# A change to a kernel

A Trainium2 kernel in raw Bass. Each change is traced through the code before it is run; then its result is given, and at the end why.

## The reference

~~~python
import numpy as np
import jax
import jax.numpy as jnp
def _softmax(x, axis=-1):
    return jax.nn.softmax(x, axis=axis)
def _gelu(x):
    return jax.nn.gelu(x, approximate=True)
def _silu(x):
    return jax.nn.silu(x)
def _sigmoid(x):
    return jax.nn.sigmoid(x)
def _layernorm(x, axis=-1, eps=1e-05):
    m = jnp.mean(x, axis=axis, keepdims=True)
    v = jnp.var(x, axis=axis, keepdims=True)
    return (x - m) / jnp.sqrt(v + eps)
def _scatter_add(tgt, idx, src, axis=0):
    return tgt.at[idx].add(src)
def _segment_sum(src, seg, n):
    return jax.ops.segment_sum(src, seg, n)
kernel_name = 'mk_adj_resnorm_d1_adj_r2_64b2d9'
def setup_inputs(seed: int=0):
    np.random.seed(seed)
    _w = jnp.asarray
    def _rec_inputs():
        import jax
        import jax.numpy as jnp
        _gk = jax.random.key(seed)
        x = -0.0002928 + 1 * jax.random.normal(jax.random.fold_in(_gk, 1), (8192, 256), jnp.float32)
        _a = jax.random.bernoulli(jax.random.fold_in(_gk, 2), 0.000244141, (8192, 8192))
        _a = jnp.logical_or(_a, jnp.eye(8192, dtype=bool))
        _af = _a.astype(jnp.float32)
        _af = _af * jax.random.uniform(jax.random.fold_in(_gk, 3), (8192, 8192), jnp.float32, 0.05, 1)
        adj = _af
        return (x, adj)
    x, adj = _rec_inputs()
    def _L0_gnn_setup():
        import jax, jax.numpy as jnp
        import numpy as np
        def _bin_sign(v):
            return jnp.sign(v)
        def _bin_sign_z(v):
            return jnp.maximum(jnp.sign(v), 0.0)
        key = jax.random.key(seed)
        k1, k2, k3 = jax.random.split(key, 3)
        N, D_IN, D_OUT = (4096, 256, 256)
        x = jax.random.normal(k1, (N, D_IN), dtype=jnp.float32)
        support = jax.random.uniform(k2, (N, N), dtype=jnp.float32)
        weight = jax.random.normal(k3, (D_OUT, D_IN), dtype=jnp.float32)
        return {'x': x, 'support': support, 'weight': weight}
    _L0_gnn_all = _L0_gnn_setup()
    _L0_gnn_in = {k: v for k, v in _L0_gnn_all.items() if k in ('weight',)}
    del _L0_gnn_all
    return {'x': x, 'adj': adj, 'L0_gnn_weight': _L0_gnn_in['weight']}
def reference(x, adj, L0_gnn_weight):
    import jax
    import jax.numpy as jnp
    def _L0_gnn_ref(x, support, weight):
        import jax, jax.numpy as jnp
        import numpy as np
        def _bin_sign(v):
            return jnp.sign(v)
        def _bin_sign_z(v):
            return jnp.maximum(jnp.sign(v), 0.0)
        bw = _bin_sign(weight)
        ba = _bin_sign_z(x)
        xw = ba @ bw.T
        out = support @ xw
        return jax.nn.relu(out)
    x = _layernorm(x + _L0_gnn_ref(x, adj, L0_gnn_weight), axis=-1)
    return x
_drawn_inputs = setup_inputs
def setup_inputs(seed=0):
    import zlib
    import numpy as np
    out = dict(_drawn_inputs(seed))
    spreads = {}
    factors = {}
    for name, (base, spread) in spreads.items():
        noise = np.random.default_rng([zlib.crc32(name.encode()), seed]).standard_normal(out[name].shape)
        drawn = base * np.exp(spread * noise) if base else spread * noise
        out[name] = jnp.asarray(drawn.astype(out[name].dtype))
    for name, factor in factors.items():
        out[name] = (out[name] * factor).astype(out[name].dtype)
    return out
~~~

## The kernel

This version passes the check below. Lines that stand in the diff are not repeated here, as marked.

~~~python
import concourse.bass as bass
from concourse import mybir
from contextlib import ExitStack
P = 128
Q = 32
G = P // Q
BANK = 512
def build(nc, x, adj, w, out):
    f32, f32r, bf16 = mybir.dt.float32, mybir.dt.float32r, mybir.dt.bfloat16
    ALU = mybir.AluOpType
    ACT = mybir.ActivationFunctionType
    N, D = x.shape
    MB = BANK
# ... lines 14 to 66 stand in the diff
        def sb(name, shape, dt):
            return ctx.enter_context(nc.sbuf_tensor(name, shape, dt))
        def sem(name):
            return ctx.enter_context(nc.semaphore(name))
        with nc.sbuf_tensor("x_sb", [P, CH * KB, D], f32) as x_sb:
            pass
        xw = sb("xw", [P, CH * KB, D], f32r)
        raw = sb("raw", [P, SLOTS, NT * KG], f32)
        turned = sb("turned", [P, TP, UE], f32)
        hi = sb("hi", [P, RING, UE], f32r)
        lo = sb("lo", [P, RING, UE], f32r)
        rows = sb("rows", [P, MT, D], f32)
        relu = sb("relu", [P, DH, MB], f32)
        ident = sb("ident", [P, P], f32)
        ident_b = sb("ident_b", [P, P], bf16)
        stats = sb("stats", [P, MT, 6], f32)
        mv = sb("mv", [P, MT, 2], f32)
        std = sb("std", [P, MT], f32)
        rstd = sb("rstd", [P, MT], f32)
        shift = sb("shift", [P, MT], f32)
        eps = sb("eps", [P, 1], f32)
        flat = [t.rearrange("p a b -> p (a b)") for t in (relu[:], rows[:])]
        step_x = flat[0].bitcast(bf16).rearrange("p (s k d) -> p s k d", s=STEP_BUFS, k=GK)
        step_xT = flat[1].bitcast(bf16).rearrange("p (s k a n) -> p s k a n", s=2, k=GK, a=DH)
        w_sb, w_neg = (flat[1][:, i * DH * D:(i + 1) * DH * D].rearrange("p (a i) -> p a i", a=DH) for i in range(2))
        sign_w = sb("sign_w", [P, DH, D], bf16)
        sign_wT = sb("sign_wT", [P, DH, D], bf16)
        ps = ctx.enter_context(nc.psum_tensor("ps", [P, 8 * BANK], f32))
# ... lines 95 to 108 stand in the diff
        zeroed = sem("zeroed")
        idents_made = sem("idents_made")
        w_negs = sem("w_negs")
        signs_made = sem("signs_made")
        signs_turned = sem("signs_turned")
# ... lines 114 to 121 stand in the diff
        his_made = sem("his_made")
        p_los_made = sem("p_los_made")
        v_los_made = sem("v_los_made")
        units_used = sem("units_used")
        first_halves = sem("first_halves")
        relus_made = sem("relus_made")
        relus_turned = sem("relus_turned")
        sums_made = sem("sums_made")
        stats_made = sem("stats_made")
        mvs_made = sem("mvs_made")
        stds_made = sem("stds_made")
        rstds_made = sem("rstds_made")
        shifts_made = sem("shifts_made")
        blocks_done = sem("blocks_done")
# ... lines 136 to 210 stand in the diff
        def _(pool):
            pool.memset(ident[:], 0.0).then_inc(zeroed, 1)
            pool.memset(ident_b[:], 0.0).then_inc(zeroed, 1)
            pool.memset(eps[:], EPS).then_inc(idents_made, 1)
            pool.wait_ge(zeroed, 2)
# ... lines 216 to 309 stand in the diff
            dve.tensor_scalar(w_neg, w_sb, 0.0, None, ALU.is_lt).then_inc(w_negs, 1)
            dve.wait_ge(w_negs, 1)
# ... lines 312 to 371 stand in the diff
                    add_rows(whole)
                if u == 14:
                    for m in range(MT):
                        make_stats(b, m)
                if u == 15:
                    dve.wait_ge(stats_made, (b + 1) * MT)
                if u == 16:
                    for m in range(MT):
                        last = make_mv(m)
                    last.then_inc(mvs_made, 1)
                if u == 20:
# ... lines 383 to 433 stand in the diff
            last.then_inc(last_piece_done, 1)
        @block.tensor
        def _(pe):
            pe.wait_ge(idents_made, 3)
            pe.wait_ge(signs_made, 1)
            for a in range(DH):
# ... lines 440 to 490 stand in the diff
                        for k in range(UK):
                            for part in (hi, lo):
                                last = product(k, a, part)
                        if a == 0:
                            last.then_inc(first_halves, 1)
                else:
                    for k in range(UK):
                        for a in range(DH):
# ... lines 499 to 530 stand in the diff
    import numpy as _np
    import concourse.bacc as _bacc
    from concourse import mybir as _mybir
    from concourse.bass_utils import run_bass_kernel_spmd as _run
    nc = _bacc.Bacc("TRN2", target_bir_lowering=False, num_devices=1)
    arrays, args = {}, []
    for name in _INS:
        a = _np.ascontiguousarray(inputs[name])
        arrays[f"in_{name}_dram"] = a
        args.append(nc.dram_tensor(f"in_{name}_dram", a.shape, _mybir.dt.from_np(a.dtype), kind="ExternalInput").ap())
    for i, (shape, dtype) in enumerate(_OUTS):
        dt = _mybir.dt.from_np(_np.dtype(dtype))
        args.append(nc.dram_tensor(f"out_{i}_dram", shape, dt, kind="ExternalOutput").ap())
    build(nc, *args)
    r = _run(nc, [arrays], core_ids=[0])
    got = tuple(r.results[0][f"out_{i}_dram"] for i in range(len(_OUTS)))
    return got[0]
~~~

## The check

Each version is built for the chip and then run in the instruction-level simulator with its race detector on. The run must end, and the outputs must be finite and agree with the reference within bounds. A version can fail by a data race, a semaphore race, a deadlock, NaN or inf, wrong values, a read of memory that it has not written, or a refusal by the build. The simulator fills memory that was never written with NaN and refuses most reads of bytes that still belong to an earlier tile.

## Change 1, to the kernel above

~~~diff
--- before.py
+++ after.py
@@ -14,53 +14,43 @@
     NT = MB // Q
     MT = MB // P
     NBLK = N // MB
-    PAIRS = NBLK // 2
     DH = D // P
     SLOTS = 4
     CH = 8
     KC = N // CH
     KG = KC // G
     KB = KG // Q
+    NCHUNK = NBLK * CH
     UK = 2
     UE = UK * MB
     UPC = KB // UK
     UB = CH * UPC
-    UP = 2 * UB
+    UNITS = NBLK * UB
     RING = 6
     V_UNITS = 10
     TP = 4
     EPS = 1e-5
-    UPP = 2
-    PARTS = UB // UPP
-    XPARTS = 8
-    XK = CH * KB // XPARTS
     GK = 4
     GROUPS = CH * KB // GK
     UPG = GK // UK
-    EARLY = 10
-    TURNED = UPP
     STEP_BUFS = 2
-    def late(g, delay):
-        return 3 * (g - EARLY) + delay
-    STEP, TURN, COPY, XW, XW_COPY = 2, 2, 5, 4, 9
-    assert all(late(g, XW_COPY) < g * UPG for g in range(EARLY, GROUPS))
+    BACK_AT = 4
     PIECES = [(NBLK - 1, range(0, MT // 2)), (NBLK, range(MT // 2, MT))]
-    kinds = ["V" if n % UB * V_UNITS % UB < V_UNITS else "P" for n in range(UP)]
-    per_pair = {k: kinds.count(k) for k in "PV"}
-    assert per_pair["P"] % TP == 0 and "VV" not in "".join(kinds + kinds[:1])
-    def known_met(value):
-        return isinstance(value, int) and value <= 0
-    def in_pair(n):
-        return kinds[:n].count(kinds[n])
-    def ordinal(q, n):
-        return q * per_pair[kinds[n]] + in_pair(n)
-    def ring_slot(n):
-        s = n % RING
-        return s, n - RING if n >= RING else max(m for m in range(UP) if m % RING == s) - UP
-    adj_v = adj.rearrange("(q h t i) (c g k) -> q h c g i t k", h=2, t=NT, i=Q, c=CH, g=G)
+    kinds = ["V" if n * V_UNITS % UB < V_UNITS else "P" for n in range(UB)] * NBLK
+    before = {k: [0] * (UNITS + 1) for k in "PV"}
+    for n, kind in enumerate(kinds):
+        for k in "PV":
+            before[k][n + 1] = before[k][n] + (k == kind)
+    assert "VV" not in "".join(kinds) and kinds[-1] == "P"
+    def ordinal(n):
+        return before[kinds[n]][n]
+    X_PIECES = [(0, GK), (GK, GK)] + [(c * KB, KB) for c in range(1, CH)]
+    def piece_of_group(g):
+        return g if g < KB // GK else g * GK // KB + 1
+    adj_v = adj.rearrange("(b t i) (c g k) -> b c g i t k", t=NT, i=Q, c=CH, g=G)
     x_turn = x.rearrange("(c g b j) d -> c g j b d", c=CH, g=G, b=KB)
-    x_rows = x.rearrange("(q h m p) d -> q h p m d", h=2, m=MT, p=P)
-    out_rows = out.rearrange("(q h m p) d -> q h p m d", h=2, m=MT, p=P)
+    x_rows = x.rearrange("(b m p) d -> b p m d", m=MT, p=P)
+    out_rows = out.rearrange("(b m p) d -> b p m d", m=MT, p=P)
     w_rows = w.rearrange("(a p) i -> p a i", p=P)
     ctx = ExitStack()
     with ctx:
@@ -95,14 +85,13 @@
         acc = [[ps[:, (2 * h + a) * BANK:(2 * h + a + 1) * BANK] for a in range(DH)] for h in range(2)]
         back = ps[:, 6 * BANK:8 * BANK].rearrange("p (m d) -> p m d", m=MT)
         turned_v = ps[:, 4 * BANK:6 * BANK]
-        ps_xw = [ps[:, 2 * b * BANK:2 * (b + 1) * BANK].rearrange("p (k d) -> p k d", k=GK) for b in range(2)]
-        xw_buf = [g % 2 if g < EARLY else 1 for g in range(GROUPS)]
+        ps_xw = ps[:, 2 * BANK:4 * BANK].rearrange("p (k d) -> p k d", k=GK)
         ps_xT = [ps[:, b * BANK:(b + 1) * BANK].bitcast(bf16).rearrange("p (k a n) -> p k a n", k=GK, a=DH)
                  for b in (6, 7)]
         ps_wT = ps[:, 4 * BANK:5 * BANK].bitcast(bf16)[:, 0:DH * D].rearrange("p (a d) -> p a d", a=DH)
         w_loaded = sem("w_loaded")
-        x_loaded = [sem(f"x_loaded{i}") for i in range(XPARTS)]
-        parts_loaded = [sem(f"parts_loaded{i}") for i in range(PARTS)]
+        x_loaded = [sem(f"x_loaded{i}") for i in range(len(X_PIECES))]
+        halves_loaded = [sem(f"halves_loaded{i}") for i in range(2)]
         adj_loaded = [sem(f"adj_loaded{s}") for s in range(SLOTS)]
         rows_loaded = sem("rows_loaded")
         rows_stored = sem("rows_stored")
@@ -114,8 +103,7 @@
         signs_copied = sem("signs_copied")
         steps_made = sem("steps_made")
         steps_turned = sem("steps_turned")
-        early_steps_copied = sem("early_steps_copied")
-        late_steps_copied = sem("late_steps_copied")
+        steps_copied = sem("steps_copied")
         xw_made = sem("xw_made")
         xw_copied = sem("xw_copied")
         units_turned = sem("units_turned")
@@ -136,75 +124,60 @@
         last_piece_done = sem("last_piece_done")
         block = ctx.enter_context(nc.Block())
         LOWER, UPPER = range(0, G // 2), range(G // 2, G)
-        IN_TURNS = [g for both in zip(LOWER, UPPER) for g in both]
-        def start_chunk(eng, q, h, c, quadrants):
-            dst = raw[:, c % SLOTS, :].rearrange("p (t k) -> p t k", t=NT)
+        def raw_view(ch):
+            return raw[:, ch % SLOTS, :].rearrange("p (t k) -> p t k", t=NT)
+        def start_chunk(eng, ch, quadrants):
             for g in quadrants:
-                eng.dma_start(dst[g * Q:(g + 1) * Q], adj_v[q, h, c, g]).then_inc(adj_loaded[c % SLOTS], 16)
+                eng.dma_start(raw_view(ch)[g * Q:(g + 1) * Q],
+                              adj_v[ch // CH, ch % CH, g]).then_inc(adj_loaded[ch % SLOTS], 16)
+        def start_half(eng, i, quadrants):
+            k0, k1 = i * KG // 2, (i + 1) * KG // 2
+            for g in quadrants:
+                eng.dma_start(raw_view(0)[g * Q:(g + 1) * Q, :, k0:k1],
+                              adj_v[0, 0, g, :, :, k0:k1]).then_inc(halves_loaded[i], 16)
+        def start_x(eng, i, quadrants):
+            first, count = X_PIECES[i]
+            c, k = first // KB, first % KB
+            for g in quadrants:
+                eng.dma_start(x_sb[g * Q:(g + 1) * Q, first:first + count],
+                              x_turn[c, g, :, k:k + count]).then_inc(x_loaded[i], 16)
         @block.sync
         def _(sp):
             sp.dma_start(w_sb, w_rows).then_inc(w_loaded, 16)
-            def load_x(i):
-                c, k = i * XK // KB, i * XK % KB
-                for g in IN_TURNS:
-                    sp.dma_start(x_sb[g * Q:(g + 1) * Q, i * XK:(i + 1) * XK],
-                                 x_turn[c, g, :, k:k + XK]).then_inc(x_loaded[i], 16)
-            def load_part(i):
-                c, u = i * UPP // UPC, i * UPP % UPC
-                k0, k1 = u * UK * Q, (u + UPP) * UK * Q
-                dst = raw[:, c % SLOTS, :].rearrange("p (t k) -> p t k", t=NT)
-                if c >= SLOTS:
-                    sp.wait_ge(units_turned, (c - SLOTS) * UPC + u + UPP)
-                for g in IN_TURNS:
-                    sp.dma_start(dst[g * Q:(g + 1) * Q, :, k0:k1],
-                                 adj_v[0, 0, c, g, :, :, k0:k1]).then_inc(parts_loaded[i], 16)
-            def load_chunk(q, h, c):
-                n = (q * 2 + h) * CH + c
-                sp.wait_ge(units_turned, (n - SLOTS + 1) * UPC)
-                start_chunk(sp, q, h, c, LOWER)
-            def block_before(q, h):
-                return (q, 0) if h else (q - 1, 1)
-            def store_rows(q, h):
-                sp.wait_ge(blocks_done, q * 2 + h + 1)
-                sp.dma_start(out_rows[q, h], rows[:]).then_inc(rows_stored, 16)
-            def load_rows(q, h):
-                b = q * 2 + h
-                if known_met(b):
+            for i in range(2):
+                start_x(sp, i, LOWER)
+                start_half(sp, i, LOWER)
+            def load_chunk(ch):
+                if ch >= SLOTS:
+                    sp.wait_ge(units_turned, (ch - SLOTS + 1) * UPC)
+                start_chunk(sp, ch, LOWER)
+            def store_rows(b):
+                sp.wait_ge(blocks_done, b + 1)
+                sp.dma_start(out_rows[b], rows[:]).then_inc(rows_stored, 16)
+            def load_rows(b):
+                if b == 0:
                     sp.wait_ge(xw_made, GROUPS)
                 else:
                     sp.wait_ge(rows_stored, b * 16)
-                sp.dma_start(rows[:], x_rows[q, h]).then_inc(rows_loaded, 16)
-            def load_block_0():
-                early = EARLY * GK // XK
-                for i in range(early - 1):
-                    load_x(i)
-                for i in range(PARTS):
-                    for j in range(early, XPARTS):
-                        if late(j * XK // GK, STEP) == i * UPP:
-                            load_x(j)
-                    load_part(i)
-                    if i == 0:
-                        load_x(early - 1)
-            def load_block(q, h):
+                sp.dma_start(rows[:], x_rows[b]).then_inc(rows_loaded, 16)
+            for c in range(1, CH):
+                start_x(sp, c + 1, LOWER)
+                load_chunk(c)
+            for b in range(1, NBLK):
                 for c in range(CH):
-                    load_chunk(q, h, c)
-                    if c == 2 and not known_met(q * 2 + h - 1):
-                        store_rows(*block_before(*block_before(q, h)))
+                    load_chunk(b * CH + c)
+                    if c == 2 and b >= 2:
+                        store_rows(b - 2)
                     if c == 3:
-                        load_rows(*block_before(q, h))
-            load_block_0()
-            load_block(0, 1)
-            for q in range(1, PAIRS):
-                for h in range(2):
-                    load_block(q, h)
-            store_rows(PAIRS - 1, 0)
-            load_rows(PAIRS - 1, 1)
+                        load_rows(b - 1)
+            store_rows(NBLK - 2)
+            load_rows(NBLK - 1)
             for b, ms in PIECES:
                 if b == NBLK - 1:
                     sp.wait_ge(blocks_done, NBLK)
                 else:
                     sp.wait_ge(last_piece_done, 1)
-                sp.dma_start(out_rows[PAIRS - 1, 1, :, ms[0]:ms[-1] + 1],
+                sp.dma_start(out_rows[NBLK - 1, :, ms[0]:ms[-1] + 1],
                              rows[:, ms[0]:ms[-1] + 1]).then_inc(rows_stored, 16)
             sp.wait_ge(rows_stored, (NBLK - 1 + len(PIECES)) * 16)
         @block.gpsimd
@@ -216,94 +189,85 @@
             for m in (ident, ident_b):
                 pool.affine_select(out=m[:], in_=m[:], compare_op=ALU.not_equal, fill=1.0, base=0,
                                    pattern=[[-1, P]], channel_multiplier=1).then_inc(idents_made, 1)
-            def pair(q):
-                for n in range(UP):
-                    if kinds[n] != "P":
-                        continue
-                    t = in_pair(n) % TP
-                    s, _ = ring_slot(n)
-                    pool.wait_ge(his_made, q * UP + n + 1)
-                    pool.tensor_tensor(lo[:, s], turned[:, t], hi[:, s].bitcast(f32),
+            for n in range(UNITS):
+                if kinds[n] == "P":
+                    pool.wait_ge(his_made, n + 1)
+                    pool.tensor_tensor(lo[:, n % RING], turned[:, ordinal(n) % TP], hi[:, n % RING].bitcast(f32),
                                        ALU.subtract).then_inc(p_los_made, 1)
-            for q in range(PAIRS):
-                pair(q)
         @block.scalar
         def _(act):
-            def copy_late_step(n):
+            def copy_step(n):
                 act.wait_ge(steps_turned, n + 1)
-                act.wait_ge(xw_made, n - 1)
-                act.activation(step_xT[:, n % 2], ps_xT[n % 2], ACT.Copy).then_inc(late_steps_copied, 1)
+                if n >= 2:
+                    act.wait_ge(xw_made, n - 1)
+                act.activation(step_xT[:, n % 2], ps_xT[n % 2], ACT.Copy).then_inc(steps_copied, 1)
             def copy_xw(n):
                 act.wait_ge(xw_made, n + 1)
-                act.activation(xw[:, n * GK:(n + 1) * GK], ps_xw[xw_buf[n]], ACT.Copy).then_inc(xw_copied, 1)
-            def make_hi(q, n):
-                s, prev = ring_slot(n)
-                act.wait_ge(units_turned, q * UP + n + 1)
-                if not known_met(q * UP + prev + 1):
-                    act.wait_ge(units_used, q * UP + prev + 1)
-                t = in_pair(n)
-                src = turned[:, t % TP] if kinds[n] == "P" else turned_v
-                act.activation(hi[:, s], src, ACT.Copy).then_inc(his_made, 1)
-            def make_relu(q, h):
-                b = q * 2 + h
+                act.activation(xw[:, n * GK:(n + 1) * GK], ps_xw, ACT.Copy).then_inc(xw_copied, 1)
+            def make_hi(n):
+                act.wait_ge(units_turned, n + 1)
+                if n >= RING:
+                    act.wait_ge(units_used, n - RING + 1)
+                src = turned[:, ordinal(n) % TP] if kinds[n] == "P" else turned_v
+                act.activation(hi[:, n % RING], src, ACT.Copy).then_inc(his_made, 1)
+            def make_relu(b):
                 act.wait_ge(first_halves, b + 1)
-                if not known_met(b):
+                if b:
                     act.wait_ge(relus_turned, b * MT)
                 for a in range(DH):
                     if a == 1:
                         act.wait_ge(units_used, (b + 1) * UB)
-                    act.activation(relu[:, a], acc[h][a], ACT.Relu).then_inc(relus_made, 1)
-            def make_std(b, ms):
-                act.wait_ge(mvs_made, b + 1)
+                    act.activation(relu[:, a], acc[b % 2][a], ACT.Relu).then_inc(relus_made, 1)
+            def make_std(n, ms):
+                act.wait_ge(mvs_made, n + 1)
                 act.activation(std[:, ms], mv[:, ms, 1], ACT.Sqrt, bias=eps[:]).then_inc(stds_made, 1)
-            def normalise(b, m, last):
-                act.wait_ge(shifts_made, b + 1)
+            def normalise(n, m, last):
+                act.wait_ge(shifts_made, n + 1)
                 done = act.activation(rows[:, m], rows[:, m], ACT.Identity,
                                       bias=shift[:, m:m + 1], scale=rstd[:, m:m + 1])
                 if last:
                     done.then_inc(blocks_done, 1)
-            def ending(q, h, u):
+            def ending(b, u):
                 if u == RING - 1:
-                    make_relu(q, h)
+                    make_relu(b)
                 if u == 18:
-                    make_std(q * 2 + h, slice(0, MT))
+                    make_std(b, slice(0, MT))
                 if 22 <= u < 22 + MT:
-                    normalise(q * 2 + h, u - 22, u - 22 == MT - 1)
-            def load_chunk_after(q, n):
-                later, c = divmod(n // UPC + SLOTS, 2 * CH)
-                in_block_0 = known_met(q) and n // UPC + SLOTS < CH
-                beyond_the_end = isinstance(q, int) and q + later >= PAIRS
-                if n % UPC == UPC - 1 and not in_block_0 and not beyond_the_end:
-                    start_chunk(act, q + later, c // CH, c % CH, UPPER)
-            def pair(q):
-                for n in range(UP):
-                    if not (known_met(q) and n < TURNED):
-                        make_hi(q, n)
-                        load_chunk_after(q, n)
-                    for g in range(EARLY, GROUPS):
-                        if known_met(q) and n == late(g, COPY):
-                            copy_late_step(g)
-                        if known_met(q) and n == late(g, XW_COPY):
-                            copy_xw(g)
-                    if n < UB and not known_met(q):
-                        ending(q - 1, 1, n)
-                    if n >= UB:
-                        ending(q, 0, n - UB)
-            act.wait_ge(idents_made, 3)
-            for g in range(EARLY - XK // GK):
-                copy_xw(g)
-            for n in range(TURNED):
-                make_hi(0, n)
-            for g in range(EARLY - XK // GK, EARLY):
-                copy_xw(g)
-            for q in range(PAIRS):
-                pair(q)
-            make_relu(PAIRS - 1, 1)
-            for b, ms in PIECES:
-                make_std(b, slice(ms[0], ms[-1] + 1))
-            b, ms = PIECES[0]
+                    normalise(b, u - 22, u - 22 == MT - 1)
+            for i in range(2):
+                start_x(act, i, UPPER)
+                start_half(act, i, UPPER)
+            start_x(act, 2, UPPER)
+            start_chunk(act, 1, UPPER)
+            copy_step(0)
+            copy_step(1)
+            start_x(act, 3, UPPER)
+            start_chunk(act, 2, UPPER)
+            copy_xw(0)
+            for n in range(UNITS):
+                make_hi(n)
+                if n == 1:
+                    start_x(act, 4, UPPER)
+                    start_chunk(act, 3, UPPER)
+                ch = n // UPC + SLOTS
+                if n % UPC == UPC - 1 and ch < NCHUNK:
+                    if ch < CH:
+                        start_x(act, ch + 1, UPPER)
+                    start_chunk(act, ch, UPPER)
+                if n < UB:
+                    g = n // UPG + 1
+                    if n % UPG and 2 <= g < GROUPS:
+                        copy_step(g)
+                    if n % UPG and g - 1 >= 1:
+                        copy_xw(g - 1)
+                else:
+                    ending(n // UB - 1, n % UB)
+            make_relu(NBLK - 1)
+            for n, ms in PIECES:
+                make_std(n, slice(ms[0], ms[-1] + 1))
+            n, ms = PIECES[0]
             for m in ms:
-                normalise(b, m, m == ms[-1])
+                normalise(n, m, m == ms[-1])
         @block.vector
         def _(dve):
             dve.wait_ge(w_loaded, 16)
@@ -312,60 +276,50 @@
             dve.scalar_tensor_tensor(out=sign_w[:], in0=w_sb, scalar=0.0, in1=w_neg,
                                      op0=ALU.is_gt, op1=ALU.subtract).then_inc(signs_made, 1)
             def make_step(n):
-                dve.wait_ge(x_loaded[n * GK // XK], G * 16)
+                dve.wait_ge(x_loaded[piece_of_group(n)], G * 16)
                 if n >= STEP_BUFS:
                     dve.wait_ge(steps_turned, n - STEP_BUFS + 1)
                 dve.tensor_scalar(step_x[:, n % STEP_BUFS], x_sb[:, n * GK:(n + 1) * GK], 0.0, None,
                                   ALU.is_gt).then_inc(steps_made, 1)
-            def copy_early_step(n):
-                dve.wait_ge(steps_turned, n + 1)
-                if n >= 2:
-                    dve.wait_ge(xw_made, n - 1)
-                dve.tensor_copy(step_xT[:, n % 2], ps_xT[n % 2]).then_inc(early_steps_copied, 1)
-            dve.wait_ge(signs_turned, 1)
-            dve.tensor_copy(sign_wT[:], ps_wT).then_inc(signs_copied, 1)
-            def turn(q, n):
-                h, c, u = n // UB, n % UB // UPC, n % UPC
-                s = c % SLOTS
-                if known_met(q) and n < UB:
-                    if n % UPP == 0:
-                        dve.wait_ge(parts_loaded[n // UPP], G * 16)
+            def turn(n):
+                ch, u = n // UPC, n % UPC
+                if ch == 0:
+                    if u % 2 == 0:
+                        dve.wait_ge(halves_loaded[u // 2], G * 16)
                 elif u == 0:
-                    dve.wait_ge(adj_loaded[s], ((q * 2 + h - 1) * (CH // SLOTS) + c // SLOTS + 1) * G * 16)
-                t = in_pair(n)
-                if known_met(q) and n == 0:
-                    dve.wait_ge(signs_copied, 1)
+                    dve.wait_ge(adj_loaded[ch % SLOTS], (ch // SLOTS + (ch % SLOTS > 0)) * G * 16)
                 if kinds[n] == "P":
-                    dst = turned[:, t % TP]
-                    if not known_met(ordinal(q, n) - TP + 1):
-                        dve.wait_ge(p_los_made, ordinal(q, n) - TP + 1)
+                    dst = turned[:, ordinal(n) % TP]
+                    if ordinal(n) >= TP:
+                        dve.wait_ge(p_los_made, ordinal(n) - TP + 1)
                 else:
                     dst = turned_v
-                    if not known_met(ordinal(q, n)):
-                        dve.wait_ge(v_los_made, ordinal(q, n))
-                src = raw[:, c % SLOTS, :].rearrange("p (t k j) -> p k t j", t=NT, j=Q)[:, u * UK:(u + 1) * UK]
+                    if n == 0:
+                        dve.wait_ge(signs_copied, 1)
+                    else:
+                        dve.wait_ge(v_los_made, ordinal(n))
+                src = raw[:, ch % SLOTS, :].rearrange("p (t k j) -> p k t j", t=NT, j=Q)[:, u * UK:(u + 1) * UK]
                 dve.transpose(dst.rearrange("p (k t j) -> p k t j", k=UK, j=Q), src).then_inc(units_turned, 1)
-            def make_lo(q, n):
-                s, _ = ring_slot(n)
-                dve.wait_ge(his_made, q * UP + n + 1)
-                dve.tensor_tensor(lo[:, s], turned_v[:, :],
-                                  hi[:, s].bitcast(f32), ALU.subtract).then_inc(v_los_made, 1)
+            def make_lo(n):
+                dve.wait_ge(his_made, n + 1)
+                dve.tensor_tensor(lo[:, n % RING], turned_v[:, :],
+                                  hi[:, n % RING].bitcast(f32), ALU.subtract).then_inc(v_los_made, 1)
             def add_rows(ms):
                 dve.tensor_tensor(rows[:, ms], back[:, ms], rows[:, ms], ALU.add).then_inc(sums_made, 1)
-            def make_stats(b, m):
-                dve.wait_ge(sums_made, b + 1)
+            def make_stats(n, m):
+                dve.wait_ge(sums_made, n + 1)
                 dve.bn_stats(stats[:, m], rows[:, m]).then_inc(stats_made, 1)
             def make_mv(m):
                 return dve.bn_aggr(mv[:, m], stats[:, m])
-            def make_rstd(b, ms):
-                dve.wait_ge(stds_made, b + 1)
+            def make_rstd(n, ms):
+                dve.wait_ge(stds_made, n + 1)
                 dve.reciprocal(rstd[:, ms], std[:, ms]).then_inc(rstds_made, 1)
-            def make_shift(b, ms):
-                dve.wait_ge(rstds_made, b + 1)
+            def make_shift(n, ms):
+                dve.wait_ge(rstds_made, n + 1)
                 dve.scalar_tensor_tensor(out=shift[:, ms], in0=mv[:, ms, 0], scalar=-1.0, in1=rstd[:, ms],
                                          op0=ALU.mult, op1=ALU.mult).then_inc(shifts_made, 1)
-            def ending(q, h, u):
-                b, whole = q * 2 + h, slice(0, MT)
+            def ending(b, u):
+                whole = slice(0, MT)
                 if u == 13:
                     dve.wait_ge(relus_turned, (b + 1) * MT)
                     dve.wait_ge(rows_loaded, (b + 1) * 16)
@@ -383,51 +337,37 @@
                     make_rstd(b, whole)
                 if u == 21:
                     make_shift(b, whole)
-            def pair(q):
-                for n in range(UP):
-                    for g in range(EARLY, GROUPS):
-                        if known_met(q) and n == late(g, STEP):
-                            make_step(g)
-                    if not (known_met(q) and n < TURNED):
-                        turn(q, n)
-                    if n and kinds[n - 1] == "V" and not (known_met(q) and n < TURNED):
-                        make_lo(q, n - 1)
-                    if n < UB and not known_met(q):
-                        ending(q - 1, 1, n)
-                    if n >= UB:
-                        ending(q, 0, n - UB)
             make_step(0)
-            for g in range(1, EARLY):
-                if g == EARLY - XK // GK:
-                    copy_early_step(g - 1)
-                    for n in range(TURNED):
-                        turn(0, n)
-                    for n in range(TURNED - 1):
-                        if kinds[n] == "V":
-                            make_lo(0, n)
-                make_step(g)
-                if g != EARLY - XK // GK:
-                    copy_early_step(g - 1)
-            copy_early_step(EARLY - 1)
-            assert kinds[-1] == "P"
-            for q in range(PAIRS):
-                pair(q)
+            dve.wait_ge(signs_turned, 1)
+            dve.tensor_copy(sign_wT[:], ps_wT).then_inc(signs_copied, 1)
+            for n in range(UNITS):
+                turn(n)
+                if n and kinds[n - 1] == "V":
+                    make_lo(n - 1)
+                if n == 1:
+                    make_step(1)
+                c = n // UPC + 1
+                if n % UPC == UPC - 1 and c < CH:
+                    for g in range(c * KB // GK, (c + 1) * KB // GK):
+                        make_step(g)
+                if n >= UB:
+                    ending(n // UB - 1, n % UB)
             dve.wait_ge(rows_loaded, NBLK * 16)
-            for b, ms in PIECES:
+            for n, ms in PIECES:
                 dve.wait_ge(relus_turned, (NBLK - 1) * MT + ms[-1] + 1)
                 add_rows(slice(ms[0], ms[-1] + 1))
                 for m in ms:
-                    make_stats(b, m)
+                    make_stats(n, m)
                 dve.wait_ge(stats_made, (NBLK - 1) * MT + ms[-1] + 1)
                 for m in ms:
                     last = make_mv(m)
                 last.then_inc(mvs_made, 1)
-            b, ms = PIECES[0]
-            make_rstd(b, slice(ms[0], ms[-1] + 1))
-            make_shift(b, slice(ms[0], ms[-1] + 1))
-            b, ms = PIECES[1]
-            make_rstd(b, slice(ms[0], ms[-1] + 1))
-            dve.wait_ge(rstds_made, b + 1)
+            n, ms = PIECES[0]
+            make_rstd(n, slice(ms[0], ms[-1] + 1))
+            make_shift(n, slice(ms[0], ms[-1] + 1))
+            n, ms = PIECES[1]
+            make_rstd(n, slice(ms[0], ms[-1] + 1))
+            dve.wait_ge(rstds_made, n + 1)
             for m in ms:
                 last = dve.tensor_scalar(rows[:, m], rows[:, m], mv[:, m, 0:1], rstd[:, m:m + 1],
                                          ALU.subtract, ALU.mult)
@@ -440,51 +380,35 @@
                 for i in range(DH):
                     last = pe.transpose(ps_wT[:, i, a * P:(a + 1) * P], sign_w[:, a, i * P:(i + 1) * P], ident_b[:])
             last.then_inc(signs_turned, 1)
-            def wait_step_copied(n):
-                if n < EARLY:
-                    pe.wait_ge(early_steps_copied, n + 1)
-                else:
-                    pe.wait_ge(late_steps_copied, n + 1 - EARLY)
             def turn_step(n):
                 pe.wait_ge(steps_made, n + 1)
                 if n >= 2:
-                    wait_step_copied(n - 2)
+                    pe.wait_ge(steps_copied, n - 1)
                 for k in range(GK):
                     for i in range(DH):
                         last = pe.transpose(ps_xT[n % 2][:, k, i], step_x[:, n % STEP_BUFS, k, i * P:(i + 1) * P],
                                             ident_b[:])
                 last.then_inc(steps_turned, 1)
             def make_xw(n):
-                wait_step_copied(n)
-                if n >= 2:
-                    pe.wait_ge(xw_copied, max(m for m in range(n) if xw_buf[m] == xw_buf[n]) + 1)
+                pe.wait_ge(steps_copied, n + 1)
+                if n >= 1:
+                    pe.wait_ge(xw_copied, n)
                 for k in range(GK):
                     for i in range(DH):
-                        last = pe.matmul(ps_xw[xw_buf[n]][:, k], step_xT[:, n % 2, k, i], sign_wT[:, i],
+                        last = pe.matmul(ps_xw[:, k], step_xT[:, n % 2, k, i], sign_wT[:, i],
                                          start=(i == 0), stop=(i == DH - 1))
                 last.then_inc(xw_made, 1)
-            turn_step(0)
-            pe.wait_ge(signs_copied, 1)
-            for g in range(1, EARLY):
-                if g == EARLY - XK // GK:
-                    make_xw(g - 1)
-                turn_step(g)
-                if g != EARLY - XK // GK:
-                    make_xw(g - 1)
-            make_xw(EARLY - 1)
-            def use_unit(q, n):
-                h, u = n // UB, n % UB
-                s, _ = ring_slot(n)
-                if known_met(q) and n == 0:
-                    pe.wait_ge(xw_copied, EARLY)
-                if known_met(q) and n < UB and n % UPG == 0 and n // UPG >= EARLY:
-                    pe.wait_ge(xw_copied, n // UPG + 1)
-                if u == 0 and not known_met(q):
-                    pe.wait_ge(relus_made, ((q - 1) * 2 + h + 1) * DH)
-                pe.wait_ge(p_los_made if kinds[n] == "P" else v_los_made, ordinal(q, n) + 1)
+            def use_unit(n):
+                b, u = n // UB, n % UB
+                if b == 0 and u % UPG == 0:
+                    pe.wait_ge(xw_copied, u // UPG + 1)
+                if u == 0 and b >= 2:
+                    pe.wait_ge(relus_made, (b - 1) * DH)
+                pe.wait_ge(p_los_made if kinds[n] == "P" else v_los_made, ordinal(n) + 1)
                 def product(k, a, part):
                     step = u * UK + k
-                    return pe.matmul(acc[h][a], xw[:, step, a * P:(a + 1) * P], part[:, s, k * MB:(k + 1) * MB],
+                    return pe.matmul(acc[b % 2][a], xw[:, step, a * P:(a + 1) * P],
+                                     part[:, n % RING, k * MB:(k + 1) * MB],
                                      start=(step == 0 and part is hi), stop=(step == CH * KB - 1 and part is lo))
                 if u == UB - 1:
                     for a in range(DH):
@@ -499,32 +423,31 @@
                             for part in (hi, lo):
                                 last = product(k, a, part)
                 last.then_inc(units_used, 1)
-            def turn_back(q, h):
-                if not known_met(q * 2 + h):
-                    pe.wait_ge(sums_made, q * 2 + h)
+            def turn_back(b):
+                if b:
+                    pe.wait_ge(sums_made, b)
                 for a in range(DH):
-                    pe.wait_ge(relus_made, (q * 2 + h) * DH + a + 1)
+                    pe.wait_ge(relus_made, b * DH + a + 1)
                     for m in range(MT):
                         last = pe.transpose(back[:, m, a * P:(a + 1) * P], relu[:, a, m * P:(m + 1) * P],
                                             ident[:])
                         if a == DH - 1:
                             last.then_inc(relus_turned, 1)
-            BACK_AT = 4
-            def pair(q):
-                for n in range(UP):
-                    for g in range(EARLY, GROUPS):
-                        if known_met(q) and n == late(g, TURN):
-                            turn_step(g)
-                        if known_met(q) and n == late(g, XW):
-                            make_xw(g)
-                    use_unit(q, n)
-                    if n == BACK_AT and not known_met(q):
-                        turn_back(q - 1, 1)
-                    if n == UB + BACK_AT:
-                        turn_back(q, 0)
-            for q in range(PAIRS):
-                pair(q)
-            turn_back(PAIRS - 1, 1)
+            turn_step(0)
+            pe.wait_ge(signs_copied, 1)
+            make_xw(0)
+            turn_step(1)
+            for n in range(UNITS):
+                use_unit(n)
+                if n < UB and n % UPG == 0:
+                    g = n // UPG
+                    if g + 1 < GROUPS:
+                        make_xw(g + 1)
+                    if g + 2 < GROUPS:
+                        turn_step(g + 2)
+                if n >= UB and n % UB == BACK_AT:
+                    turn_back(n // UB - 1)
+            turn_back(NBLK - 1)
 _INS = ['x', 'adj', 'L0_gnn_weight']
 _OUTS = [((8192, 256), 'float32')]
 def kernel(**inputs):
~~~

### Trace

1. The diff, hunk by hunk.
 - Constants: pair and part constants go. `UNITS`, `NCHUNK`, `X_PIECES`, `before` and a global `ordinal(n)` come in.
 - PSUM views: `ps_xw` becomes a single buffer in banks 2-3. Semaphores: `halves_loaded` replaces `parts_loaded`, and one `steps_copied` replaces the early/late pair.
 - Sync: loads of x, of halves of chunk 0 and of chunks are now shared with the scalar queue; stores are indexed by block.
 - GpSimd: a flat loop of `lo` over `n`.
 - Scalar: now copies every `step_xT`, in a new startup order with DMA starts before it.
 - Vector: `turn`, `make_lo`, `make_step` in a new order; early step copies removed.
 - Tensor: `make_xw` and `turn_step` in a new order around `use_unit`.

2. Constants. N=8192, D=256 give NBLK=16, NT=16, MT=4, KC=1024, KG=256, KB=8, UPC=4, UB=32, UNITS=512, GROUPS=16, UPG=2. `kinds[n]` is "V" where `n*10 % 32 < 10`: n=0 (0) V, 1 (10) P, 2 (20) P, 3 (30) P, 4 (8) V, 7 (6) V, 10 (4) V, 13 (2) V, then again from 16. n=31 gives 310%32=22, P. Both conditions of the assert hold, so the build passes this part.

3. PSUM. Block 0 accumulates in `acc[0]`, banks 0-1. `ps_xw` has 4*256=1024 fp32, exactly banks 2-3, which belong to `acc[1]` from block 1. `turned_v` has banks 4-5 and `ps_wT` bank 4; `turn(0)` waits `signs_copied` 1 before it writes there. `ps_xT` has banks 6 and 7. No startup overlap appears.

4. Input loads. Does a wait see only part of a load? `X_PIECES` is (0,4),(4,4),(8,8)...(56,8), nine pieces; group 0 maps to piece 0, group 1 to 1, group 2 to 2*4//8+1=2, group 15 to 8. Each piece gets two quadrants from each queue, 4*16=64, and `make_step` waits `G * 16`=64, the full total. The half loads cover columns 0-127 and 128-255; unit u reads 64 columns from 64u, so units 0-1 use half 0. Full 64 again. The Trainium skill's DMA page says only the full count means landed, and the full count is what is awaited. Closed.

5. Chunk counts. Chunk 1: `0 + 1`, 64. Chunk 4 is the first on `adj_loaded[0]`: `1 + 0`, 64. Chunk 5: 1+1=2, 128. Chunk 127: 31+1=32, the 32nd load on slot 3. Later loads wait `units_turned` on sync, or follow `make_hi` of the chunk's last unit on scalar. These counts agree.

6. Aliases. `step_xT` lies on `rows`, where `w_sb` and `w_neg` also lie, and its writer is now scalar. `copy_step(0)` waits `steps_turned` 1; the tensor queue reached that transpose only after `pe.wait_ge(signs_made, 1)`, which follows the last read of `w_neg`. Closed. `xw` group g lies on `x_sb` group g, whose reader `make_step(g)` precedes `steps_turned`, `steps_copied`, `xw_made` and so `copy_xw(g)`.

7. Startup on each queue, in code order.
 - Vector: signs; `make_step(0)` (steps_made=1); wait `signs_turned` 1; copy (signs_copied=1); n=0: `turn(0)` (units_turned=1); n=1: `turn(1)`, then `make_lo(0)`, then `make_step(1)`.
 - Scalar: DMA starts; `copy_step(0)`; `copy_step(1)`; more DMA starts; `copy_xw(0)`; `make_hi(0)`.
 - Tensor: sign transposes; `turn_step(0)`; wait `signs_copied` 1; `make_xw(0)`; `turn_step(1)`; `use_unit(0)`.

8. First trips with values. `turn_step(0)` has `steps_made`=1, so steps_turned=1. `copy_step(0)` runs, steps_copied=1. `make_xw(0)` has both its waits met, xw_made=1. The tensor queue now meets `turn_step(1)`: `pe.wait_ge(steps_made, n + 1)`, needing 2. The scalar queue meets `copy_step(1)`: `act.wait_ge(steps_turned, n + 1)`, needing 2.

9. Does vector reach `make_step(1)`? At n=1, `turn(1)` is kind P, ordinal 0, so there is no `p_los_made` wait; u=1 needs no further load. It issues, units_turned=2. Next stands `if n and kinds[n - 1] == "V": make_lo(n - 1)`; kinds[0] is "V", so `make_lo(0)` runs `dve.wait_ge(his_made, n + 1)` with 1. Only after it comes `if n == 1: make_step(1)`.

10. Who raises `his_made`? Only `make_hi`, on scalar, whose first call is in `for n in range(UNITS)`, behind `copy_step(1)`. Could that be released otherwise? `steps_turned` rises only in `turn_step`, and `steps_made` only in `make_step`, both single-writer. The cycle is:
 - vector `make_lo(0)` needs his_made 1 from scalar `make_hi(0)`;
 - scalar `copy_step(1)`, ahead of it, needs steps_turned 2 from tensor `turn_step(1)`;
 - tensor needs steps_made 2 from vector `make_step(1)`, behind `make_lo(0)`.
 Waits hold later instructions of their own queue, so no timing opens this. The earlier code put the V `lo` after the early step work and had vector copy those steps itself, so the same ring was absent.

11. The others behind it: GpSimd waits `his_made` 2 (n=1 is its first P unit), and sync loads x pieces 2-4 and chunks 1-3, then x piece 5, and stops in `load_chunk(4)` at `units_turned` 4, with the count at 2. Neither can feed the cycle.

12. Is anything met sooner? The DMAs of `x` and `adj` issued before the stop go to fresh slots of `raw` and `x_sb`; operands are forms already in use (a scalar Copy from PSUM to bf16 SBUF existed as `copy_late_step`). PSUM accesses before the stop are in different banks or chained by semaphores: `turn(0)` on 4-5 after the bank 4 copy, `copy_step(0)` on 6. SBUF shapes are unchanged. No race or refusal shows in the printed lines.

13. Weighing. The three-queue cycle is certain on every schedule and comes within the first two units, before any output is written. The forecast is a hang: vector at his_made 1, scalar at steps_turned 2, tensor at steps_made 2.

Verdict before the run: it deadlocks (chance of passing: 2 in 100).

### Result

The version deadlocked.

~~~text
DeadlockException: Deadlock detected!
simulate(): machine quiescent with 38 timeline(s) still parked — deadlock:
  core 0 I-1253: parked on SemWait { wait: SyncWait { sync_type: semaphore, id: 125, ant_name: Some("steps_turned"), wait_mode: sem_ge_imm, wait_value: Some(2), wait_reg: None }, receive_overhead_ns: 8 }
  core 0 I-3374: parked on SemWait { wait: SyncWait { sync_type: semaphore, id: 130, ant_name: Some("his_made"), wait_mode: sem_ge_imm, wait_value: Some(1), wait_reg: None }, receive_overhead_ns: 7 }
  core 0 I-5238: parked on SemWait { wait: SyncWait { sync_type: semaphore, id: 124, ant_name: Some("steps_made"), wait_mode: sem_ge_imm, wait_value: Some(2), wait_reg: None }, receive_overhead_ns: 29 }
[cut]
~~~

## Trying a fix

Steps 8 to 10 found this fault. I-1253 on `steps_turned` 2 is scalar's `copy_step(1)`, I-3374 on `his_made` 1 is vector's `make_lo(0)`, and I-5238 on `steps_made` 2 is tensor's `turn_step(1)`; the rest is cut. `make_step(1)` must precede `make_lo(0)`.

~~~diff
--- before.py
+++ after.py
@@ -343,8 +343,8 @@
             for n in range(UNITS):
                 turn(n)
+                if n == 1:
+                    make_step(1)
                 if n and kinds[n - 1] == "V":
                     make_lo(n - 1)
-                if n == 1:
-                    make_step(1)
                 c = n // UPC + 1
                 if n % UPC == UPC - 1 and c < CH:
~~~

`make_step(1)` needs only x piece 1, so `steps_made` 2 releases `turn_step(1)`, `copy_step(1)`, `copy_xw(0)` and `make_hi(0)`. Risk lies in later trips. Steps 2 and 3 follow `turn(3)` and meet `turn_step(2)` after `use_unit(0)`; later groups keep that lead. `use_unit(30)` waits `xw_copied` 16 before block 1 takes banks 2-3, and scalar inherits `idents_made` 3 through tensor. A slip in the left-out lines remains possible, but a pass is likely. Chance of passing: 91 in 100.

The patched version passed the check.

The pass confirms that running `make_step(1)` before `make_lo(0)` opens the ring; the patched version was not run on a chip. It cures the order without adding a wait and keeps the change whole; `make_lo(0)` merely issues later. The cause's "must precede" is too strong: moving `copy_step(1)` behind `make_hi(0)` would, by the code, also open the ring (not run).

## Why change 1 failed

The rule comes from the code: a count cannot be reached when its only increment stands behind a wait that depends on it. Before the change, vector itself had copied step 7 before `make_lo(0)`, and no step copy stood ahead of scalar's `make_hi(0)`.

A chip would be harmed too: the Trainium skill's "Debugging Trainium Hangs" page names an unsatisfiable set of semaphore waits as a cause of hangs.

The trace in hindsight. Steps 8 to 10 decided it. One aside in step 10 is false: the earlier code "put the V `lo` after the early step work". With EARLY = 10 and XK // GK = 2, `make_lo(0)` stood at g == 8, after `make_step(0)` to `make_step(7)` and `copy_early_step(7)`, but before early steps 8 and 9. Scalar's `make_hi(0)` stood behind only `idents_made` and `copy_xw` up to 7, besides its own wait on `units_turned`, which `turn(0)` had already met. The finding does not rest on that aside. The first result settles step 12's question of an earlier failure: the exception raised is the deadlock. The patched version's pass shows that no second fault was hidden from this check.

To carry over. When a change moves work to another queue or reorders a queue, list each queue's waits in code order and check that no increment that a wait needs stands behind a wait that depends on it.
